# A change to a kernel

A Trainium2 kernel in Tile for eight cores. Each change is traced through the code before it is run; then its result is given, and at the end why.

## The reference

~~~python
import numpy as np
import jax
import jax.numpy as jnp
def _softmax(x, axis=-1):
    return jax.nn.softmax(x, axis=axis)
def _gelu(x):
    return jax.nn.gelu(x, approximate=True)
def _silu(x):
    return jax.nn.silu(x)
def _sigmoid(x):
    return jax.nn.sigmoid(x)
def _layernorm(x, axis=-1, eps=1e-05):
    m = jnp.mean(x, axis=axis, keepdims=True)
    v = jnp.var(x, axis=axis, keepdims=True)
    return (x - m) / jnp.sqrt(v + eps)
def _scatter_add(tgt, idx, src, axis=0):
    return tgt.at[idx].add(src)
def _segment_sum(src, seg, n):
    return jax.ops.segment_sum(src, seg, n)
kernel_name = 'mk_adj_resnorm_d2_adj_r2_e969e7'
def setup_float32(seed: int=0):
    np.random.seed(seed)
    _w = jnp.asarray
    def _rec_inputs():
        import jax
        import jax.numpy as jnp
        _gk = jax.random.key(0)
        x = -0.0002928 + 1 * jax.random.normal(jax.random.fold_in(_gk, 1), (8, 1024, 128), jnp.float32)
        _w = (1.0 + jnp.arange(1024, dtype=jnp.float32)) ** (-0.5)
        _w = _w / _w.mean()
        _pij = jnp.clip(0.00195312 * _w[:, None] * _w[None, :], 0.0, 1.0)
        _a = jax.random.uniform(jax.random.fold_in(_gk, 2), (8, 1024, 1024)) < _pij
        _af = _a.astype(jnp.float32)
        adj = _af
        return (x, adj)
    x, adj = _rec_inputs()
    def _L0_gnn_setup():
        import jax, jax.numpy as jnp
        import numpy as np
        H = 128
        EPS_RENORM = 1e-10
        EPS_LN = 1e-12
        key = jax.random.key(0)
        ks = jax.random.split(key, 10)
        B, N = (8, 1024)
        hidden_state = jax.random.normal(ks[0], (B, N, H), dtype=jnp.float32)
        adjacency_matrix = jax.random.randint(ks[1], (B, N, N), 0, 2).astype(jnp.float32)
        def lin(kw, kb):
            W = jax.random.normal(kw, (H, H), dtype=jnp.float32) * (2.0 / (H + H)) ** 0.5
            bound = 1.0 / np.sqrt(H)
            b = jax.random.uniform(kb, (H,), minval=-bound, maxval=bound, dtype=jnp.float32)
            return (W, b)
        Wl, bl = lin(ks[2], ks[3])
        Ws, bs = lin(ks[4], ks[5])
        Wr, br = lin(ks[6], ks[7])
        ln_w = jnp.ones((H,), dtype=jnp.float32)
        ln_b = jnp.zeros((H,), dtype=jnp.float32)
        return {'hidden_state': hidden_state, 'adjacency_matrix': adjacency_matrix, 'Wl': Wl, 'bl': bl, 'Ws': Ws, 'bs': bs, 'Wr': Wr, 'br': br, 'ln_w': ln_w, 'ln_b': ln_b}
    _L0_gnn_all = _L0_gnn_setup()
    _L0_gnn_in = {k: v for k, v in _L0_gnn_all.items() if k in ('Wl', 'bl', 'Ws', 'bs', 'Wr', 'br', 'ln_w', 'ln_b')}
    del _L0_gnn_all
    def _L1_gnn_setup():
        import jax, jax.numpy as jnp
        import numpy as np
        B, N, C_IN, C_OUT = (8, 1024, 128, 128)
        key = jax.random.key(0)
        k1, k2, k3 = jax.random.split(key, 3)
        x = jax.random.normal(k1, (B, N, C_IN), dtype=jnp.float32)
        adj = jax.random.uniform(k2, (B, N, N), dtype=jnp.float32)
        limit = float(np.sqrt(6.0 / (C_IN + C_OUT)))
        weight = jax.random.uniform(k3, (C_IN, C_OUT), minval=-limit, maxval=limit, dtype=jnp.float32)
        bias = jnp.zeros((C_OUT,), dtype=jnp.float32)
        return {'x': x, 'adj': adj, 'weight': weight, 'bias': bias}
    _L1_gnn_all = _L1_gnn_setup()
    _L1_gnn_in = {k: v for k, v in _L1_gnn_all.items() if k in ('weight', 'bias')}
    del _L1_gnn_all
    return {'x': x, 'adj': adj, 'L0_gnn_Wl': _L0_gnn_in['Wl'], 'L0_gnn_bl': _L0_gnn_in['bl'], 'L0_gnn_Ws': _L0_gnn_in['Ws'], 'L0_gnn_bs': _L0_gnn_in['bs'], 'L0_gnn_Wr': _L0_gnn_in['Wr'], 'L0_gnn_br': _L0_gnn_in['br'], 'L0_gnn_ln_w': _L0_gnn_in['ln_w'], 'L0_gnn_ln_b': _L0_gnn_in['ln_b'], 'L1_gnn_weight': _L1_gnn_in['weight'], 'L1_gnn_bias': _L1_gnn_in['bias']}
def reference_float32(x, adj, L0_gnn_Wl, L0_gnn_bl, L0_gnn_Ws, L0_gnn_bs, L0_gnn_Wr, L0_gnn_br, L0_gnn_ln_w, L0_gnn_ln_b, L1_gnn_weight, L1_gnn_bias):
    import jax
    import jax.numpy as jnp
    def _L0_gnn_ref(hidden_state, adjacency_matrix, Wl, bl, Ws, bs, Wr, br, ln_w, ln_b):
        import jax, jax.numpy as jnp
        import numpy as np
        H = 128
        EPS_RENORM = 1e-10
        EPS_LN = 1e-12
        B, N, Hd = hidden_state.shape
        temper = Hd ** 0.5
        u = jnp.einsum('bnh,bmh->bnm', hidden_state, hidden_state) / temper
        scores = jax.nn.softmax(u, axis=-1)
        delta = scores * adjacency_matrix
        att = delta / (jnp.sum(delta, axis=2, keepdims=True) + EPS_RENORM)
        i = jnp.arange(N)[:, None]
        j = jnp.arange(N)[None, :]
        att_left = jnp.where(j > i, att, 0.0)
        att_self = jnp.where(j == i, att, 0.0)
        att_right = jnp.where(j < i, att, 0.0)
        h_left = hidden_state @ Wl.T + bl
        h_self = hidden_state @ Ws.T + bs
        h_right = hidden_state @ Wr.T + br
        ctx = jnp.einsum('bnm,bmh->bnh', att_left, h_left) + jnp.einsum('bnm,bmh->bnh', att_self, h_self) + jnp.einsum('bnm,bmh->bnh', att_right, h_right)
        mu = jnp.mean(ctx, axis=-1, keepdims=True)
        var = jnp.mean((ctx - mu) ** 2, axis=-1, keepdims=True)
        o = ln_w * ((ctx - mu) / jnp.sqrt(var + EPS_LN)) + ln_b
        return jax.nn.relu(o)
    def _L1_gnn_ref(x, adj, weight, bias):
        import jax, jax.numpy as jnp
        import numpy as np
        B, N, C_IN, C_OUT = (8, 1024, 128, 128)
        d_inv_sqrt = (jnp.sum(adj, axis=-1) + 1e-05) ** (-0.5)
        adj_norm = d_inv_sqrt[..., :, None] * adj * d_inv_sqrt[..., None, :]
        support = jnp.einsum('bni,io->bno', x, weight)
        return jnp.einsum('bnm,bmo->bno', adj_norm, support) + bias
    x = _layernorm(x + _L0_gnn_ref(x, adj, L0_gnn_Wl, L0_gnn_bl, L0_gnn_Ws, L0_gnn_bs, L0_gnn_Wr, L0_gnn_br, L0_gnn_ln_w, L0_gnn_ln_b), axis=-1)
    x = _layernorm(x + _L1_gnn_ref(x, adj, L1_gnn_weight, L1_gnn_bias), axis=-1)
    return x
_drawn_inputs = setup_float32
def setup_float32(seed=0):
    import zlib
    import numpy as np
    out = dict(_drawn_inputs(seed))
    spreads = {'L0_gnn_ln_w': (1.0, 0.2), 'L0_gnn_ln_b': (0.0, 0.1), 'L1_gnn_bias': (0.0, 0.1)}
    factors = {'L0_gnn_bl': 3.313, 'L0_gnn_bs': 8.0}
    for name, (base, spread) in spreads.items():
        noise = np.random.default_rng([zlib.crc32(name.encode()), seed]).standard_normal(out[name].shape)
        drawn = base * np.exp(spread * noise) if base else spread * noise
        out[name] = jnp.asarray(drawn.astype(out[name].dtype))
    for name, factor in factors.items():
        out[name] = (out[name] * factor).astype(out[name].dtype)
    return out
def setup_inputs():
    return {k: jnp.asarray(v).astype(jnp.bfloat16) for k, v in setup_float32(0).items()}
def reference(**inputs):
    out = reference_float32(**{k: v.astype(jnp.float32) for k, v in inputs.items()})
    return jax.tree.map(lambda v: v.astype(jnp.bfloat16), out)
~~~

## The kernel

This version passes the check below.

~~~python
from concourse import mybir
from concourse.libnrt import PhysicalAddress, get_dma_mask_from_physical, logical_to_physical_core_id
BF = mybir.dt.bfloat16
F32 = mybir.dt.float32
I32 = mybir.dt.int32
AF = mybir.ActivationFunctionType
ALU = mybir.AluOpType
ET = mybir.EngineType
SCALE = 128.0 ** -0.5
Z_LIMIT_BITS = 0x53000000
def input_shard_spec():
    c = ("core_a", "core_b", "hbm")
    return {"x": (c, None, None), "adj": (c, None, None)}
BOOST = {
    "d1": 2.3, "Pb3": -3.8, "E20": -1.3, "Sp3": -6.2, "ep": -1.7, "Xb0": 1.1, "Xb2": -1.8, "h7":
    -5.8, "E21": -1.4, "Z3": -5.5, "res3": -3.7, "bd0": 7.3, "bd1": 6.4, "pm3": -0.5, "pm2": -4.5,
    "res0": -7.3, "bd2": 0.4, "res1": 4.4, "Z1": 1.1, "Pb1": -3.0, "deg2": -4.9, "hc4": -0.4, "rr2":
    -2.0, "Pc2": -4.2, "wt": -1.5, "ry2": 3.3, "X00": -4.1, "deg0": 4.2, "res2": -0.4, "Pb0": -3.1,
    "Xb1": -7.9, "X01": 1.9, "h2": 5.5, "Z0": -7.4, "xb2": -7.6, "xb0": 0.5, "var1": 6.2, "g51":
    0.5, "gw3": 6.8, "hc1": 6.4, "xb3": 4.3, "g31": 6.5, "g40": 3.3, "g10": 3.3, "E11": -0.9, "g41":
    -1.3, "g20": 1.2, "y2": -7.5, "g30": 0.9, "var3": -0.3, "ln1": 4.0, "Pa0": -1.3, "st1": -3.8,
    "E00": 2.8, "Sp2": 1.7, "cB0": 6.9, "xb1": 4.6, "g42": -0.4, "g73": -5.7, "had1": -0.2, "g23":
    0.5, "g43": 1.3, "tt2": -0.2, "g32": -2.0, "r20": -1.8, "X11": 3.6, "ep1": -0.4, "hc6": 3.1,
    "g50": 2.0, "r2": -1.9, "g22": 0.8, "rr": 1.6, "h5": -0.2, "r3": -0.8, "vl": -4.9, "Sp1": -1.5,
    "Pc3": 1.7, "g21": -1.0, "Pb2": -4.1, "g63": 1.0, "Pc1": -0.9, "had2": -1.1, "r21": -1.5, "hc0":
    2.3, "X21": -3.3, "g53": -1.7, "hc7": -0.1, "sq1": -7.6, "g60": 1.3, "E10": 2.0, "g01": -1.6,
    "var2": 2.6, "r23": -6.5, "o1": 1.1, "deg1": 1.0, "var0": 2.0, "cA3": -4.2, "Pa2": 3.2, "B":
    0.4, "gw": -5.0, "g12": -4.3, "gw2": -4.9, "d3": 1.9, "ry1": 1.9, "Pa1": -1.6, "rs1": 1.7,
    "rr3": 0.3, "g11": -0.7, "o2": 4.6, "g70": 5.5, "X30": 0.1, "tt1": 1.2, "h3": 0.9, "E01": 6.4,
    "g02": 1.8, "G0": 6.8, "Xb3": -5.6, "Pc0": 1.1, "o0": -0.4, "gw1": 1.2, "h0": 2.0, "zd3": 0.6,
    "cB3": -6.1, "cA1": -7.7, "st3": 3.4, "y1": 0.9, "X20": 1.7, "ln3": 0.9, "sq2": 1.9, "X31": 0.3,
    "deg3": -0.1, "zd2": -1.9, "hc5": -1.3, "Sp0": -3.0
}
class Planner:
    def __init__(self, slots):
        self.items, self.by, self.slots, self.goal = [], {}, slots, {}
    def add(self, name, eng, dur, fn, deps=(), alloc=None, free=None, at=0.0):
        self.by[name] = len(self.items)
        self.items.append((name, eng, dur, fn, tuple(deps), alloc, free, at))
    def lat(self, d, i):
        a, b = self.items[d][1], self.items[i][1]
        if a == b:
            return 0.0 if a == "PE" else 0.14
        return 0.16 if a in ("ACT", "DVE") else 0.2
    def order(self, boost=()):
        n = len(self.items)
        deps = [[self.by[d] for d in it[4]] for it in self.items]
        prio = [it[2] + self.goal.get(it[0], -6.0 if self.goal else 0.0) for it in self.items]
        for i in reversed(range(n)):
            for d in deps[i]:
                assert d < i, (self.items[i][0], self.items[d][0])
                prio[d] = max(prio[d], self.items[d][2] + self.lat(d, i) + prio[i])
        for name, v in dict(boost).items():
            if name in self.by:
                prio[self.by[name]] += v
        end, start, free_at = {}, {}, {}
        clock = {it[1]: 0.0 for it in self.items}
        slots = {k: [(0.0, i) for i in range(v)] for k, v in self.slots.items()}
        self.slot = {}
        todo, out = set(range(n)), []
        while todo:
            best = None
            for i in todo:
                name, eng, dur, fn, _, alloc, free, at = self.items[i]
                if any(d not in end for d in deps[i]):
                    continue
                if alloc and not slots[alloc]:
                    continue
                t = max([at, clock[eng]] + [end[d] + self.lat(d, i) for d in deps[i]])
                if alloc:
                    t = max(t, min(slots[alloc])[0])
                key = (t, -prio[i], i)
                if best is None or key < best[0]:
                    best = (key, i)
            assert best is not None, [self.items[i][0] for i in sorted(todo)]
            (t, _, _), i = best
            name, eng, dur, fn, _, alloc, free, at = self.items[i]
            if alloc:
                k = min(slots[alloc])
                slots[alloc].remove(k)
                self.slot[name] = k[1]
            start[i], end[i] = t, t + dur
            clock[eng] = t + dur
            if free:
                slots[self.items[self.by[free]][5]].append((t + dur + 0.18, self.slot[free]))
            todo.remove(i)
            out.append(i)
        out.sort(key=lambda i: (start[i], i))
        self.span = max([end[self.by[k]] + v for k, v in self.goal.items()] or end.values())
        self.start = {self.items[i][0]: start[i] for i in out}
        return [(self.items[i][0], self.items[i][3]) for i in out]
def kernel(tc, ins, outs):
    nc = tc.nc
    x, adj, out = ins["x"], ins["adj"], outs[0]
    with tc.sbuf_pool(name="sb", bufs=1) as pool, \
            tc.psum_pool(name="ps", bufs=1) as ps, \
            tc.manual_schedule(engines={ET.PE, ET.DVE, ET.Activation, ET.Pool, ET.SP}):
        def mm(dst, lhsT, rhs, start=False, **kw):
            nc.tensor.matmul(dst, lhsT=lhsT, rhs=rhs, start=start, stop=True, skip_group_check=True, **kw)
        xT = pool.tile([128, 1024], BF, name="xT")
        nc.sync.dma_start_transpose(out=xT[:].rearrange("p (o n) -> p o n", o=1), in_=x[0])
        w4 = pool.tile([128, 4, 128], BF, name="w4")
        cols = pool.tile([128, 4], BF, name="cols")
        lnw = pool.tile([128, 128], BF, name="lnw")
        lnb = pool.tile([128, 1], BF, name="lnb")
        lnbf = pool.tile([128, 2], F32, name="lnbf")
        xTb = pool.tile([128, 1024], F32, name="xTb")
        ip = pool.tile([128, 128], I32, name="ip")
        ic = pool.tile([128, 128], I32, name="ic")
        nc.gpsimd.iota(ip[:], pattern=[[0, 128]], base=0, channel_multiplier=1)
        nc.gpsimd.iota(ic[:], pattern=[[1, 128]], base=0, channel_multiplier=0)
        nc.sync.dma_start(out=w4[:, 0], in_=ins["L0_gnn_Wl"][:, :])
        nc.scalar.dma_start(out=w4[:, 1], in_=ins["L0_gnn_Ws"][:, :])
        nc.scalar.dma_start(out=w4[:, 2], in_=ins["L0_gnn_Wr"][:, :])
        nc.scalar.preload_act_table_set("natural_log_exp_and_others")
        for i, n in enumerate(["L0_gnn_bl", "L0_gnn_bs", "L0_gnn_br"]):
            nc.gpsimd.dma_start(out=cols[:, i:i + 1], in_=ins[n].rearrange("(p o) -> p o", o=1))
        adjq = []
        for q in range(4):
            t = pool.tile([128, 8, 256], BF, name=f"adjq{q}")
            nc.sync.dma_start_transpose(out=t[:], in_=adj[0, q * 256:(q + 1) * 256, :])
            adjq.append(t)
        nc.scalar.dma_start(out=w4[:, 3], in_=ins["L1_gnn_weight"][:, :])
        nc.gpsimd.dma_start(out=lnw[:], in_=ins["L0_gnn_ln_w"][:].partition_broadcast(128))
        nc.gpsimd.dma_start(out=lnb[:], in_=ins["L0_gnn_ln_b"].rearrange("(p o) -> p o", o=1))
        nc.gpsimd.dma_start(out=cols[:, 3:4], in_=ins["L1_gnn_bias"].rearrange("(p o) -> p o", o=1))
        ones = pool.tile([128, 256], BF, name="ones")
        jw = pool.tile([1, 1], F32, name="jw")
        eps5 = pool.tile([128, 1], F32, name="eps5")
        nc.vector.memset(ones[:], 1.0)
        nc.vector.memset(eps5[:], 1e-5)
        nc.vector.tensor_tensor(out=ip[:], in0=ip[:], in1=ic[:], op=ALU.bitwise_and)
        for s in (4, 2, 1):
            nc.vector.scalar_tensor_tensor(out=ip[:], in0=ip[:], scalar=s, in1=ip[:], op0=ALU.logical_shift_right, op1=ALU.bitwise_xor)
        nc.vector.tensor_scalar(out=ip[:], in0=ip[:], scalar1=1, scalar2=None, op0=ALU.bitwise_and)
        had_c = pool.tile([128, 128], BF, name="had_c")
        had_r = pool.tile([128, 128], BF, name="had_r")
        nc.vector.tensor_scalar(out=had_c[:], in0=ip[:], scalar1=-2.0, scalar2=1.0, op0=ALU.mult, op1=ALU.add)
        nc.vector.memset(had_c[:, 0:1], 0.0)
        cen = pool.tile([128, 128], BF, name="cen")
        ident = pool.tile([128, 128], BF, name="ident")
        perm = pool.tile([128, 2, 2, 128], BF, name="perm")
        zsel = pool.tile([128, 4, 128], BF, name="zsel")
        nc.gpsimd.memset(zsel[:], 0.0)
        for g in range(4):
            nc.gpsimd.memset(zsel[32 * g:32 * g + 32, g, 0:1], 1e-16 / 32)
        nc.gpsimd.memset(cen[:], -1.0 / 128)
        nc.gpsimd.affine_select(out=cen[:], in_=cen[:], pattern=[[-1, 128]], compare_op=ALU.not_equal, fill=127.0 / 128, base=0, channel_multiplier=1)
        nc.gpsimd.memset(ident[:], 0.0)
        nc.gpsimd.affine_select(out=ident[:], in_=ident[:], pattern=[[-1, 128]], compare_op=ALU.not_equal, fill=1.0, base=0, channel_multiplier=1)
        nc.gpsimd.memset(perm[:], 0.0)
        for jj in range(2):
            for k2 in range(2):
                nc.gpsimd.affine_select(out=perm[:, jj, k2], in_=perm[:, jj, k2], pattern=[[-2, 128]], compare_op=ALU.not_equal, fill=1.0, base=128 * jj - k2, channel_multiplier=1)
        wt = pool.tile([128, 3, 128], BF, name="wt")
        bias_h = pool.tile([128, 3, 128], F32, name="bias_h")
        bias_g = pool.tile([128, 128], F32, name="bias_g")
        cc2 = pool.tile([128, 2, 128], BF, name="cc2")
        t1 = pool.tile([128, 128], BF, name="t1")
        hc = pool.tile([128, 8, 3, 128], BF, name="hc")
        zpa = pool.tile([128, 4, 64], BF, name="zpa")
        r2 = pool.tile([128, 1], BF, name="r2")
        flag = pool.tile([1, 1], F32, name="flag")
        dsc = pool.tile([128, 2, 8], F32, name="dsc")
        degb = pool.tile([128, 8], BF, name="degb")
        deg = pool.tile([128, 8], F32, name="deg")
        epsd = pool.tile([128, 8], F32, name="epsd")
        bd = pool.tile([128, 8, 128], F32, name="bd")
        Eq = [pool.tile([128, 8, 256], BF, name=f"Eq{q}") for q in range(4)]
        Pq = [pool.tile([128, 8, 256], BF, name=f"Pq{q}") for q in range(4)]
        Sp = pool.tile([128, 8, 128], BF, name="Sp")
        Xb = pool.tile([128, 8, 128], BF, name="Xb")
        outq = [pool.tile([128, 2, 128], BF, name=f"outq{q}") for q in range(4)]
        Dg = pool.tile([128, 8, 128], BF, name="Dg")
        mx = pool.tile([128, 8], BF, name="mx")
        mxf = pool.tile([128, 8], F32, name="mxf")
        mc = pool.tile([128, 2], F32, name="mc")
        every = pool.tile([128, 4, 8, 256], BF, name="every")
        st = {}
        bank = {"E": [ps.tile([128, 4, 256], F32, name=f"E{i}") for i in range(2)],
                "M": [ps.tile([128, 512], F32, name=f"M{i}") for i in range(4)]}
        turn = {"E": 0, "M": 0}
        work = {}
        def psum(kind):
            turn[kind] += 1
            return bank[kind][(turn[kind] - 1) % len(bank[kind])]
        def wk(shape, dt, name):
            if name not in work:
                work[name] = [0] + [pool.tile(shape, dt, name=f"{name}{i}") for i in range(2)]
            work[name][0] ^= 1
            return work[name][1 + work[name][0]]
        warm = bank["M"][0]
        for i in range(12):
            nc.tensor.matmul(warm[:, 0:256], lhsT=ones[:, 0:128], rhs=ones[:], start=True, stop=True)
        nc.vector.tensor_copy(out=jw[:], in_=warm[0:1, 0:1])
        PL = Planner({"E": 2, "M": 4})
        REST = [((2, 7), (7, 8)), ((4, 8), (0, 2)), ((0, 4), (6, 8)), ((1, 6), (0, 1))]
        ADJ_AT = (14.8, 16.9, 19.0, 21.1)
        def tile_m(key):
            st[key] = psum("M")
            return st[key]
        def blk(q):
            return slice(2 * q, 2 * q + 2)
        def f_E(q, hh, shift=False):
            pe = psum("E")
            st["E", q, hh] = pe
            for ii in range(4):
                i = 4 * hh + ii
                mm(pe[:, ii], xT[:, i * 128:(i + 1) * 128], xT[:, q * 256:(q + 1) * 256], start=ii % 2 == 0)
                if shift:
                    for jj in range(2):
                        mm(pe[:, ii, jj * 128:(jj + 1) * 128], ones[:, 0:128], Dg[:, 2 * q + jj])
        def f_X(q, hh):
            nc.scalar.activation(Eq[q][:, 4 * hh:4 * hh + 4], st["E", q, hh][:], AF.Exp, scale=SCALE)
        def f_W():
            pw = tile_m("pw")
            for i in range(3):
                mm(pw[:, i * 128:(i + 1) * 128], w4[:, i], had_c[:], start=i == 0)
        def f_wt():
            nc.scalar.activation(wt[:], st["pw"][:, 0:384].rearrange("p (a b) -> p a b", a=3), AF.Copy, scale=1.0 / 128)
        def f_B():
            pb = tile_m("pb")
            for i in range(3):
                mm(pb[:, i * 128:(i + 1) * 128], cols[:, i:i + 1].to_broadcast([128, 128]), had_c[:], start=i == 0)
        def f_bias():
            nc.vector.tensor_scalar(out=bias_h[:], in0=st["pb"][:, 0:384].rearrange("p (a b) -> p a b", a=3), scalar1=1.0 / 128, scalar2=None, op0=ALU.mult)
            nc.vector.memset(bias_h[:, :, 0:1], 1e-6)
        def f_h(m):
            mm(tile_m(("h", m))[:, 0:384], xT[:, m * 128:(m + 1) * 128], wt[:], start=True)
        def f_hc(m):
            nc.vector.tensor_tensor(out=hc[:, m], in0=st["h", m][:, 0:384].rearrange("p (a b) -> p a b", a=3), in1=bias_h[:], op=ALU.add)
        def f_gw():
            pw2 = tile_m("pw2")
            mm(pw2[:, 0:128], w4[:, 3], cen[:], start=True)
            mm(pw2[:, 128:256], cols[:, 3:4].to_broadcast([128, 128]), cen[:])
        def f_gw1():
            nc.vector.tensor_copy(out=t1[:], in_=st["pw2"][:, 0:128])
            nc.vector.tensor_copy(out=bias_g[:], in_=st["pw2"][:, 128:256])
        def f_gw2():
            mm(st["pw2"][:, 256:384], t1[:], cen[:])
        def f_gw3():
            nc.vector.tensor_copy(out=cc2[:, 0], in_=st["pw2"][:, 256:384])
            nc.vector.tensor_copy(out=cc2[:, 1], in_=cen[:])
        def f_hadr():
            nc.vector.tensor_scalar(out=had_r[:], in0=ip[:], scalar1=-2.0, scalar2=1.0, op0=ALU.mult, op1=ALU.add)
            nc.vector.tensor_tensor(out=had_r[:], in0=had_r[:], in1=lnw[:], op=ALU.mult)
            nc.vector.memset(had_r[0:1, :], 0.0)
        def f_Z(q):
            cz = tile_m(("cz", q))
            for i in range(8):
                for g in range(4):
                    mm(cz[32 * g:32 * g + 32, 256:320], ones[:, 0:32], Eq[q][:, i, 64 * g:64 * g + 64], start=i == 0, tile_position=(0, 32 * g))
        def f_deg(q):
            for kk in range(2):
                for i in range(8):
                    mm(st["cz", q][:, 320 + kk:321 + kk], adjq[q][:, i, kk * 128:(kk + 1) * 128], ones[:, 0:1])
        def f_zd(q):
            nc.vector.tensor_copy(out=zpa[:, q], in_=st["cz", q][:, 256:320])
            nc.vector.tensor_copy(out=deg[:, blk(q)], in_=st["cz", q][:, 320:322])
        def f_d(q):
            lnd = wk([128, 2], F32, name="lnd")
            nc.scalar.activation(lnd[:], deg[:, blk(q)], AF.Ln, bias=eps5[:])
            nc.scalar.activation(dsc[:, 0, blk(q)], lnd[:], AF.Exp, scale=-0.5)
            nc.scalar.activation(dsc[:, 1, blk(q)], lnd[:], AF.Exp, scale=0.5)
        def f_bd(q):
            nc.gpsimd.tensor_copy(out=degb[:, blk(q)], in_=deg[:, blk(q)])
            nc.gpsimd.tensor_tensor(out=bd[:, blk(q)], in0=bias_g[:].unsqueeze(1).to_broadcast([128, 2, 128]), in1=dsc[:, 1, blk(q)].unsqueeze(2).to_broadcast([128, 2, 128]), op=ALU.mult)
        def f_P(q, eng, a, b):
            eng.tensor_tensor(out=Pq[q][:, a:b], in0=Eq[q][:, a:b], in1=adjq[q][:, a:b], op=ALU.mult)
        def f_pm(q):
            pm = wk([128, 3, 2, 128], BF, name="pm")
            st["pm", q] = pm
            dg = Pq[q][:, blk(q)].rearrange("p a (c b) -> p (a c) b", b=128)[:, 0::3]
            for s, (cm, op) in enumerate(((1, ALU.is_gt), (1, ALU.is_equal), (-1, ALU.is_gt))):
                nc.gpsimd.affine_select(out=pm[:, s], in_=dg, pattern=[[0, 2], [-cm, 128]], compare_op=op, fill=0.0, base=0, channel_multiplier=cm)
        def f_cA(q):
            cz = st["cz", q]
            for i in list(range(*REST[q][0])) + list(range(*REST[q][1])):
                mm(cz[:, 0:256], hc[:, i, 2 if i < 2 * q else 0], Pq[q][:, i])
        def f_cB(q):
            n0 = 2 * q
            cz, pm = st["cz", q], st["pm", q]
            mm(cz[:, 128:256], hc[:, n0, 2], Pq[q][:, n0, 128:256])
            mm(cz[:, 0:128], hc[:, n0 + 1, 0], Pq[q][:, n0 + 1, 0:128])
            for g in range(4):
                mm(cz[:, 64 * g:64 * g + 64], zsel[:, g], zpa[:, q])
            for s in range(3):
                for jj in range(2):
                    mm(cz[:, jj * 128:(jj + 1) * 128], hc[:, n0 + jj, s], pm[:, s, jj])
        def f_sq(q):
            st["sq", q] = wk([128, 256], BF, name="sq")
            nc.scalar.activation(st["sq", q][:], st["cz", q][:, 0:256], AF.Square)
        def f_var(q):
            mm(st["cz", q][:, 256:512], ones[:, 0:128], st["sq", q][:], start=True)
        def f_ln(q):
            st["lv", q] = wk([128, 256], F32, name="lv")
            nc.scalar.activation(st["lv", q][:], st["cz", q][:, 256:512], AF.Ln)
        def f_rs(q):
            st["rs", q] = wk([128, 256], F32, name="rs")
            nc.scalar.activation(st["rs", q][:], st["lv", q][:], AF.Exp, scale=-0.5)
        def f_tt(q):
            st["tt", q] = wk([128, 256], BF, name="tt")
            nc.vector.tensor_tensor(out=st["tt", q][:], in0=st["cz", q][:, 0:256], in1=st["rs", q][:], op=ALU.mult)
        def f_had(q):
            cz = st["cz", q]
            mm(cz[:, 0:256], had_r[:], st["tt", q][:], start=True)
        def f_y(q):
            st["y", q] = wk([128, 256], BF, name="yT")
            nc.vector.scalar_tensor_tensor(out=st["y", q][:], in0=st["cz", q][:, 0:256], scalar=lnbf[:, 1:2], in1=xTb[:, q * 256:(q + 1) * 256], op0=ALU.max, op1=ALU.add)
        def f_ry(q):
            ry = tile_m(("ry", q))
            for jj in range(2):
                mm(ry[:, 256 * jj:256 * jj + 256], st["y", q][:, jj * 128:(jj + 1) * 128], cc2[:], start=jj == 0)
        def f_st(q):
            ss = wk([128, 2], F32, name="ss")
            st["ss", q] = ss
            jk = wk([128, 128], BF, name="jk")
            for jj in range(2):
                nc.scalar.activation(jk[:], st["ry", q][:, 256 * jj + 128:256 * jj + 256], AF.Square, scale=128.0 ** -0.5, accum_out=ss[:, jj:jj + 1])
        def f_r2(q):
            st["r2", q] = wk([128, 2], F32, name="r2q")
            nc.scalar.activation(st["r2", q][:], st["ss", q][:], AF.Ln, bias=eps5[:])
            nc.scalar.activation(st["r2", q][:], st["r2", q][:], AF.Exp, scale=-0.5)
        def f_Sp(q):
            sc = wk([128, 2, 2], F32, name="sc")
            st["sc", q] = sc
            nc.vector.tensor_tensor(out=sc[:], in0=st["r2", q][:].unsqueeze(1).to_broadcast([128, 2, 2]), in1=dsc[:, :, blk(q)], op=ALU.mult)
            ry = st["ry", q][:].rearrange("p (a b) -> p a b", a=2)
            nc.vector.tensor_tensor(out=Sp[:, blk(q)], in0=ry[:, :, 0:128], in1=sc[:, 0].unsqueeze(2).to_broadcast([128, 2, 128]), op=ALU.mult)
        def f_Xb(q):
            for jj in range(2):
                nc.vector.scalar_tensor_tensor(out=Xb[:, 2 * q + jj], in0=st["ry", q][:, 256 * jj + 128:256 * jj + 256], scalar=st["sc", q][:, 1, jj:jj + 1], in1=bd[:, 2 * q + jj], op0=ALU.mult, op1=ALU.add)
        def f_G(g):
            t = psum("E")[:, 0:2].rearrange("p a b -> p (a b)") if g < 2 else tile_m(("gm", g))[:]
            st["G", g] = t[:, 0:256].rearrange("p (a b) -> p a b", a=2)
        def f_gcn(j, g):
            for k2 in range(2):
                mm(st["G", g][:, k2], adjq[g][:, j, k2::2], Sp[:, j], start=j == 0 and k2 == 0)
        def f_res(q):
            for k2 in range(2):
                for jj in range(2):
                    mm(st["G", q][64 * jj:64 * jj + 64, k2], perm[:, jj, k2, 64 * jj:64 * jj + 64], Xb[:, 2 * q + jj], tile_position=(0, 64 * jj))
        def f_lnb():
            nc.gpsimd.tensor_copy(out=lnbf[:, 0:1], in_=lnb[:])
            nc.gpsimd.tensor_scalar(out=lnbf[:, 1:2], in0=lnb[:], scalar1=-1.0, scalar2=None, op0=ALU.mult)
        def f_xb(q):
            k = slice(256 * q, 256 * q + 256)
            nc.gpsimd.tensor_scalar(out=xTb[:, k], in0=xT[:, k], scalar1=lnbf[:, 0:1], scalar2=None, op0=ALU.add)
        def f_rr():
            nc.vector.reduce_max(out=r2[:], in_=zpa[:], axis=mybir.AxisListType.XY)
        def f_rr2():
            st["pr"] = tile_m("pr")
            mm(st["pr"][0:1, 128:256], r2[:], ident[:], start=True)
        def f_rr3():
            nc.vector.reduce_max(out=flag[:], in_=st["pr"][0:1, 128:256], axis=mybir.AxisListType.X)
        def f_vl():
            st["unsafe"] = nc.values_load(flag[:].bitcast(I32), engines=[ET.PE, ET.DVE, ET.Activation, ET.Pool], min_val=0, max_val=0x7FFFFFFF)
        def f_ep():
            pd = tile_m("ep")
            for g in range(4):
                for k2 in range(2):
                    for jj in range(2):
                        mm(pd[:, 2 * g + k2:2 * g + k2 + 1], perm[:, jj, k2], degb[:, 2 * g + jj:2 * g + jj + 1], start=g + k2 + jj == 0)
        def f_ep1():
            nc.vector.tensor_scalar(out=epsd[:], in0=st["ep"][:, 0:8], scalar1=1e-5, scalar2=1e-5, op0=ALU.add, op1=ALU.mult)
        s3 = pool.tile([128, 8], F32, name="s3")
        r3 = pool.tile([128, 8], F32, name="r3")
        jkf = pool.tile([128, 128], BF, name="jkf")
        def sq_act(g):
            for k2 in range(2):
                k = 2 * g + k2
                nc.scalar.activation(jkf[:], st["G", g][:, k2], AF.Square, scale=128.0 ** -0.5, accum_out=s3[:, k:k + 1])
            for k in (2 * g, 2 * g + 1):
                nc.scalar.activation(r3[:, k:k + 1], s3[:, k:k + 1], AF.Ln, bias=epsd[:, k:k + 1])
            nc.scalar.activation(r3[:, blk(g)], r3[:, blk(g)], AF.Exp, scale=-0.5)
        def scale_out(g):
            nc.vector.tensor_tensor(out=outq[g][:], in0=st["G", g][:], in1=r3[:, blk(g)].unsqueeze(2).to_broadcast([128, 2, 128]), op=ALU.mult)
        def out_act(g):
            nc.scalar.activation(outq[g][:, 0], st["G", g][:, 0], AF.Copy, scale=r3[:, 2 * g:2 * g + 1])
        def out_dve(g):
            nc.vector.tensor_scalar(out=outq[g][:, 1], in0=st["G", g][:, 1], scalar1=r3[:, 2 * g + 1:2 * g + 2], scalar2=None, op0=ALU.mult)
        from functools import partial as F
        PE, ACT, DVE, POOL = "PE", "ACT", "DVE", "POOL"
        A = PL.add
        for q in range(4):
            for hh in range(2):
                A(f"E{q}{hh}", PE, 0.525, F(f_E, q, hh), at=11.85, alloc="E")
                A(f"X{q}{hh}", ACT, 0.9, F(f_X, q, hh), [f"E{q}{hh}"], free=f"E{q}{hh}")
        A("W", PE, 0.27, f_W, at=12.5, alloc="M")
        A("wt", ACT, 0.38, f_wt, ["W"], free="W")
        A("B", PE, 0.17, f_B, at=12.8, alloc="M")
        A("bias", DVE, 0.6, f_bias, ["B"], free="B")
        for m in range(8):
            A(f"h{m}", PE, 0.17, F(f_h, m), ["wt"], alloc="M")
            A(f"hc{m}", DVE, 0.48, F(f_hc, m), [f"h{m}", "bias"], free=f"h{m}")
        A("hadr", DVE, 0.6, f_hadr, at=15.0)
        A("gw", PE, 0.13, f_gw, at=15.0, alloc="M")
        A("gw1", DVE, 0.4, f_gw1, ["gw"])
        A("gw2", PE, 0.07, f_gw2, ["gw1"])
        A("gw3", DVE, 0.3, f_gw3, ["gw2"], free="gw")
        A("lnb", POOL, 0.26, f_lnb, at=15.0)
        for q in range(4):
            A(f"xb{q}", POOL, 0.75, F(f_xb, q), ["lnb"])
        hall = [f"hc{m}" for m in range(8)]
        for q in range(4):
            ex = [f"X{q}0", f"X{q}1"]
            at = ADJ_AT[q]
            A(f"Pa{q}", DVE, 0.34, F(f_P, q, nc.vector, 2 * q, 2 * q + 2), ex, at=at)
            (a, b), (c, d) = REST[q]
            A(f"Pb{q}", DVE, 0.07 + 0.134 * (b - a), F(f_P, q, nc.vector, a, b), ex, at=at)
            A(f"Pc{q}", POOL, 0.07 + 0.53 * (d - c), F(f_P, q, nc.gpsimd, c, d), ex, at=at)
            A(f"pm{q}", POOL, 1.06, F(f_pm, q), [f"Pa{q}"])
            A(f"Z{q}", PE, 0.36, F(f_Z, q), ex, alloc="M")
            A(f"deg{q}", PE, 0.38, F(f_deg, q), [f"Z{q}"], at=at)
            A(f"zd{q}", DVE, 0.2, F(f_zd, q), [f"deg{q}"])
            A(f"d{q}", ACT, 0.52, F(f_d, q), [f"zd{q}"])
            A(f"cA{q}", PE, 0.79, F(f_cA, q), [f"Pb{q}", f"Pc{q}", f"zd{q}"] + hall)
            A(f"cB{q}", PE, 0.66, F(f_cB, q), [f"cA{q}", f"pm{q}"])
            A(f"sq{q}", ACT, 0.26, F(f_sq, q), [f"cB{q}"])
            A(f"var{q}", PE, 0.13, F(f_var, q), [f"sq{q}"])
            A(f"ln{q}", ACT, 0.27, F(f_ln, q), [f"var{q}"])
            A(f"rs{q}", ACT, 0.31, F(f_rs, q), [f"ln{q}"])
            A(f"tt{q}", DVE, 0.35, F(f_tt, q), [f"rs{q}"])
            A(f"had{q}", PE, 0.13, F(f_had, q), [f"tt{q}", "hadr"])
            A(f"y{q}", DVE, 0.4, F(f_y, q), [f"had{q}", f"xb{q}"], free=f"Z{q}")
            A(f"ry{q}", PE, 0.26, F(f_ry, q), [f"y{q}", "gw3"], alloc="M")
            A(f"st{q}", ACT, 0.54, F(f_st, q), [f"ry{q}"])
            A(f"r2{q}", ACT, 0.43, F(f_r2, q), [f"st{q}"])
        for q in range(4):
            A(f"bd{q}", POOL, 0.7, F(f_bd, q), [f"d{q}", "gw1"])
            A(f"Sp{q}", DVE, 0.54, F(f_Sp, q), [f"r2{q}", f"d{q}"])
            A(f"Xb{q}", DVE, 0.53, F(f_Xb, q), [f"Sp{q}", f"bd{q}"], free=f"ry{q}")
        A("ep", PE, 0.38, f_ep, [f"bd{q}" for q in range(4)], alloc="M")
        A("ep1", DVE, 0.08, f_ep1, ["ep"], free="ep")
        A("rr", DVE, 0.34, f_rr, [f"zd{q}" for q in range(4)])
        A("rr2", PE, 0.08, f_rr2, ["rr"], alloc="M")
        A("rr3", DVE, 0.2, f_rr3, ["rr2"], free="rr2")
        A("vl", DVE, 0.4, f_vl, ["rr3"])
        for g in range(4):
            A(f"G{g}", PE, 0.0, F(f_G, g), ["X30", "X31"] if g < 2 else ["ry3", "ep", "rr2", "cA3"], alloc="E" if g < 2 else "M")
            for j in range(8):
                A(f"g{j}{g}", PE, 0.132, F(f_gcn, j, g), [f"G{g}", f"Sp{j // 2}", f"zd{g}"] + ([f"g0{g}"] if j else []))
            A(f"res{g}", PE, 0.14, F(f_res, g), [f"Xb{g}", f"g0{g}"])
        for g in range(4):
            gg = [f"g{j}{g}" for j in range(8)] + [f"res{g}", "ep1", "vl"]
            A(f"r{g}", ACT, 1.15, F(sq_act, g), gg)
            if g == 3:
                A(f"o{g}a", ACT, 0.26, F(out_act, g), [f"r{g}"])
                A(f"o{g}d", DVE, 0.2, F(out_dve, g), [f"r{g}"])
            else:
                A(f"o{g}", DVE, 0.36, F(scale_out, g), [f"r{g}"])
        for g in range(4):
            PL.goal[f"o{g}" if g < 3 else f"o{g}a"] = -1.25 * g
        order = PL.order(BOOST)
        cut = [n for n, _ in order].index("vl") + 1
        def emit(items):
            for name, fn in items:
                if name in PL.slot:
                    turn[PL.items[PL.by[name]][5]] = PL.slot[name]
                fn()
        emit(order[:cut])
        with tc.If(st["unsafe"] <= Z_LIMIT_BITS, preferred_fallthrough_block=True) as safe:
            emit(order[cut:])
        with safe.Else():
            for k in range(8):
                for c in range(2):
                    pu = psum("M")
                    mm(pu[:], xT[:, k * 128:(k + 1) * 128], xT[:, c * 512:(c + 1) * 512], start=True)
                    nc.vector.reduce_max(out=mc[:, c:c + 1], in_=pu[:], axis=mybir.AxisListType.X)
                nc.vector.reduce_max(out=mx[:, k:k + 1], in_=mc[:], axis=mybir.AxisListType.X)
                nc.vector.tensor_copy(out=mxf[:, k:k + 1], in_=mx[:, k:k + 1])
                nc.vector.tensor_scalar(out=Dg[:, k], in0=ident[:], scalar1=mxf[:, k:k + 1], scalar2=-1.0, op0=ALU.mult, op1=ALU.mult)
            f_gw()
            f_gw1()
            f_gw2()
            f_gw3()
            f_hadr()
            f_W()
            f_wt()
            f_B()
            f_bias()
            f_lnb()
            for m in range(8):
                f_h(m)
                f_hc(m)
            for q in range(4):
                for hh in range(2):
                    f_E(q, hh, True)
                    f_X(q, hh)
                f_Z(q)
                f_deg(q)
                f_zd(q)
                f_d(q)
                f_bd(q)
                f_xb(q)
                f_P(q, nc.vector, 2 * q, 2 * q + 2)
                f_P(q, nc.vector, *REST[q][0])
                f_P(q, nc.gpsimd, *REST[q][1])
                for f in (f_pm, f_cA, f_cB, f_sq, f_var, f_ln, f_rs, f_tt, f_had, f_y, f_ry, f_st, f_r2, f_Sp, f_Xb):
                    f(q)
            f_ep()
            f_ep1()
            for g in range(4):
                f_G(g)
                for j in range(8):
                    f_gcn(j, g)
                f_res(g)
                sq_act(g)
                scale_out(g)
        groups = [(0, 1, 4), (0, 4, 6), (0, 6, 8), (1, 1, 4), (1, 4, 8), (2, 1, 8), (3, 1, 8)]
        with tc.collective(replica_groups=[list(range(8))], shared_outs=[every[:]], sems=len(groups)) as cc:
            for arm in tc.SwitchCoreId([ET.Pool, ET.SP], n=256):
                rank = arm.logical % 8
                if rank:
                    tgt = logical_to_physical_core_id(arm.logical - rank, arm.node_id_4, trn_type="TRN2")
                    pa = PhysicalAddress.from_phys(tgt)
                    mask = get_dma_mask_from_physical(arm.pa.phys, tgt)
                    for (g, lo, hi), sem in zip(groups, cc.sems):
                        if lo <= rank < hi:
                            cc.remote_dma(every[:, g, rank], outq[g][:].rearrange("p a b -> p (a b)"), remote_sem=sem, pid=pa.pnc, routing_id=pa.rid, dma_engine_mask=mask)
                else:
                    cc.wait_entry_barrier(synchronizes=[])
                    done = set()
                    for (g, lo, hi), sem in zip(groups, cc.sems):
                        rows = slice(g * 256, (g + 1) * 256)
                        if g not in done:
                            nc.sync.dma_start(out=out[0, rows, :].rearrange("(p a) f -> p (a f)", a=2), in_=outq[g][:].rearrange("p a b -> p (a b)"))
                            done.add(g)
                        cc.wait_inc(sem, sum(16 if r < 4 else 8 for r in range(lo, hi)), acquire=[every[:, g, lo:hi]])
                        nc.sync.dma_start(out=out[lo:hi, rows, :].rearrange("r (p a) f -> p r (a f)", a=2), in_=every[:, g, lo:hi])
~~~

## The check

Each version is built for the chip and then run in the instruction-level simulator with its race detector on. The run must end, and the outputs must be finite and agree with the reference within bounds. A version can fail by a data race, a semaphore race, a deadlock, NaN or inf, wrong values, a read of memory that it has not written, or a refusal by the build. The simulator fills memory that was never written with NaN and refuses most reads of bytes that still belong to an earlier tile. Tile gives a tile its slot at its first write; tiles of one tag take their slots in the order in which the code first writes them, while other ready work may be reordered; a deadlock over slots is found when the kernel is built.

## Change 1, to the kernel above

~~~diff
--- before.py
+++ after.py
@@ -12,24 +12,22 @@
     c = ("core_a", "core_b", "hbm")
     return {"x": (c, None, None), "adj": (c, None, None)}
 BOOST = {
-    "d1": 2.3, "Pb3": -3.8, "E20": -1.3, "Sp3": -6.2, "ep": -1.7, "Xb0": 1.1, "Xb2": -1.8, "h7":
-    -5.8, "E21": -1.4, "Z3": -5.5, "res3": -3.7, "bd0": 7.3, "bd1": 6.4, "pm3": -0.5, "pm2": -4.5,
-    "res0": -7.3, "bd2": 0.4, "res1": 4.4, "Z1": 1.1, "Pb1": -3.0, "deg2": -4.9, "hc4": -0.4, "rr2":
-    -2.0, "Pc2": -4.2, "wt": -1.5, "ry2": 3.3, "X00": -4.1, "deg0": 4.2, "res2": -0.4, "Pb0": -3.1,
-    "Xb1": -7.9, "X01": 1.9, "h2": 5.5, "Z0": -7.4, "xb2": -7.6, "xb0": 0.5, "var1": 6.2, "g51":
-    0.5, "gw3": 6.8, "hc1": 6.4, "xb3": 4.3, "g31": 6.5, "g40": 3.3, "g10": 3.3, "E11": -0.9, "g41":
-    -1.3, "g20": 1.2, "y2": -7.5, "g30": 0.9, "var3": -0.3, "ln1": 4.0, "Pa0": -1.3, "st1": -3.8,
-    "E00": 2.8, "Sp2": 1.7, "cB0": 6.9, "xb1": 4.6, "g42": -0.4, "g73": -5.7, "had1": -0.2, "g23":
-    0.5, "g43": 1.3, "tt2": -0.2, "g32": -2.0, "r20": -1.8, "X11": 3.6, "ep1": -0.4, "hc6": 3.1,
-    "g50": 2.0, "r2": -1.9, "g22": 0.8, "rr": 1.6, "h5": -0.2, "r3": -0.8, "vl": -4.9, "Sp1": -1.5,
-    "Pc3": 1.7, "g21": -1.0, "Pb2": -4.1, "g63": 1.0, "Pc1": -0.9, "had2": -1.1, "r21": -1.5, "hc0":
-    2.3, "X21": -3.3, "g53": -1.7, "hc7": -0.1, "sq1": -7.6, "g60": 1.3, "E10": 2.0, "g01": -1.6,
-    "var2": 2.6, "r23": -6.5, "o1": 1.1, "deg1": 1.0, "var0": 2.0, "cA3": -4.2, "Pa2": 3.2, "B":
-    0.4, "gw": -5.0, "g12": -4.3, "gw2": -4.9, "d3": 1.9, "ry1": 1.9, "Pa1": -1.6, "rs1": 1.7,
-    "rr3": 0.3, "g11": -0.7, "o2": 4.6, "g70": 5.5, "X30": 0.1, "tt1": 1.2, "h3": 0.9, "E01": 6.4,
-    "g02": 1.8, "G0": 6.8, "Xb3": -5.6, "Pc0": 1.1, "o0": -0.4, "gw1": 1.2, "h0": 2.0, "zd3": 0.6,
-    "cB3": -6.1, "cA1": -7.7, "st3": 3.4, "y1": 0.9, "X20": 1.7, "ln3": 0.9, "sq2": 1.9, "X31": 0.3,
-    "deg3": -0.1, "zd2": -1.9, "hc5": -1.3, "Sp0": -3.0
+    "d1": 1.7, "Pb3": 0.8, "Sp3": 1.7, "ep": -7.0, "Xb0": 4.8, "h7": 2.0, "E21": 0.7, "res3": -0.8,
+    "bd0": -0.1, "pm2": -1.0, "res0": -1.7, "Z1": 0.6, "Pb1": -1.1, "wt": 6.4, "ry2": 5.0, "X00":
+    0.4, "res2": 7.2, "Pb0": -7.2, "Xb1": -5.8, "xb2": -1.6, "var1": -0.8, "xb3": 1.6, "g40": 0.5,
+    "g10": -0.3, "E11": -4.5, "g41": 1.9, "y2": -1.1, "var3": 1.2, "ln1": -6.3, "Pa0": -1.9, "st1":
+    -0.3, "E00": 3.0, "Sp2": -3.3, "g42": 7.9, "g73": 0.5, "had1": -1.9, "g23": -0.4, "g43": -7.7,
+    "tt2": -0.4, "g32": 2.9, "r20": 7.6, "X11": -0.1, "ep1": -1.5, "g50": 2.0, "r2": 7.5, "h5": 1.8,
+    "Pc3": 0.3, "Pb2": 0.1, "Pc1": -1.2, "had2": -0.1, "r21": 1.8, "hc0": 1.1, "X21": -3.1, "g53":
+    -1.1, "g60": 0.2, "g01": 1.2, "var2": 1.7, "r23": 0.1, "deg1": 2.8, "var0": -1.7, "cA3": 7.9,
+    "Pa2": -4.0, "g12": 1.2, "gw2": 5.2, "d3": 1.3, "rs1": -1.2, "rr3": 5.2, "g11": 0.9, "o2": 7.4,
+    "E01": 4.0, "g02": 1.2, "Pc0": 7.4, "h0": -0.9, "zd3": 0.9, "cB3": -2.0, "cA1": -5.9, "st3":
+    -1.2, "y1": 1.7, "ln3": 0.3, "sq2": 0.7, "X31": -4.6, "deg3": -5.8, "hadr": -4.4, "g13": 1.6,
+    "hc3": 0.3, "G2": -4.2, "bd3": -4.1, "y0": -0.1, "g00": -1.2, "ry0": 0.4, "y3": -1.0, "hc2":
+    -2.0, "X10": 4.5, "d0": -6.1, "Z2": -1.2, "pm1": -1.7, "G1": 0.2, "sq3": -1.5, "ry3": -1.2,
+    "h6": 2.0, "lnb": 5.8, "g62": 0.2, "cB2": 1.8, "g71": -1.3, "cB1": 1.3, "tt3": 4.0, "g72": 0.5,
+    "cA2": -1.6, "o3a": 5.9, "tt0": -6.3, "o3d": 1.2, "d2": -0.3, "pm0": 3.5, "h4": 4.2, "rs3":
+    -6.4, "g03": 1.3, "E30": -7.4
 }
 class Planner:
     def __init__(self, slots):
@@ -186,8 +184,8 @@
             return bank[kind][(turn[kind] - 1) % len(bank[kind])]
         def wk(shape, dt, name):
             if name not in work:
-                work[name] = [0] + [pool.tile(shape, dt, name=f"{name}{i}") for i in range(2)]
-            work[name][0] ^= 1
+                work[name] = [0] + [pool.tile(shape, dt, name=f"{name}_{i}") for i in range(4)]
+            work[name][0] = (work[name][0] + 1) % 4
             return work[name][1 + work[name][0]]
         warm = bank["M"][0]
         for i in range(12):
~~~

### Trace

1. The diff has two hunks.
   - `BOOST`: a new table of priority offsets. It alters only `prio` in `order`, and so the emission order, the PSUM slots chosen (2 "E" pairs, 4 "M" banks) and the place of `cut`.
   - `wk`: scratch names go from two tiles, `f"{name}{i}"`, to four, `f"{name}_{i}"`, rotated modulo 4. Names touched: lnd, pm, sq, lv, rs, tt, yT, ss, jk, r2q, sc.

2. Rotation by hand. `work[name] = [0] + [...]` has indices 0 to 4. The calls set the counter to 1, 2, 3, 0 and return `work[name][1 + counter]`, which is list index 2, 3, 4, 1, or tiles `_1`, `_2`, `_3`, `_0`. Index 5 never occurs. In the planned body each name is requested once per q, so four calls use four distinct tiles.

3. Can a tile be overwritten before its reader is emitted? `st["pm", q]` is written by `f_pm` and read by `f_cB`; `st["sc", q]` by `f_Sp` and `f_Xb`; `st["r2", q]` by `f_r2` and `f_Sp`. With two tiles this would depend on the third q's write being emitted after the first q's last read. With four, no reuse occurs in the planned path. In Else another four calls reuse the tiles, but each q runs there from `f_E` to `f_Xb` before the next. This closes for every order the table can give.

4. Space and names. Two extra copies of each scratch add about 2 × (1536 + 512 + 1024 + 1024 + 512 + 512 + 256 + small) ≈ 11 KiB per partition. The large existing items (adjq, Eq, Pq and every at 16 KiB each, plus about 40 KiB of others) leave the sum near 120 KiB, well below the roughly 208 KiB usable by the Trainium skill's SBUF page. No other tile has an underscore-digit name.

5. Does any consumer rely on the old order instead of a dependency? `f_cB` reads `Pq[q]` rows n0 and n0+1: Pa is a dep of pm, which is a dep of cB. It reads zpa: zd precedes cA, which precedes cB. `f_bd` reads deg, dsc and bias_g: deps d and gw1. `f_Sp` reads dsc: dep d. `f_y` reads lnbf and xTb: xb, after lnb. `f_had` reads had_r: dep hadr. `sq_act` reads epsd: dep ep1. `f_ep` reads degb: all four bd. Every read has an emitted writer, since the sort is by start and each dependent starts no earlier than the dep's end. The zero-length G items tie with g items, but the index breaks the tie with G first.

6. PSUM flags under new interleavings. In a cz bank, `f_Z` starts at i = 0 in all four quadrants. The deg columns 320 and 321 and then the cA columns 0:256 follow without start, and overwrite cleared bits. `f_var` starts only after sq and clears bits, not data, as the Trainium skill's PSUM page states, so tt still reads columns 0:256. For G, `g0{g}` carries the only start and is a dep of g1 to g7 and of res. Other groups sit in other slots. Engine sharing of a bank is serialized by Tile.

7. Slot reuse. `y{q}` frees Z's bank, and no later item reads that cz. `Xb{q}` frees ry, its last reader. A freed slot is offered at end + 0.18, so the next owner is emitted after the freeing item. `emit` sets `turn` to the slot and `psum` returns `bank[slot]`. This closes.

8. Can the greedy planner run dry on "E"? G0 and G1 take E slots after X30 and X31 and never return them. If E11 were still waiting, both slots would be gone. The table gives E11 -4.5 and E30 -7.4. Paths from all E items reach the same g0 sinks through Sp, so base priorities are close and E30 is the lowest. E items waiting on the same slot have the same t, so E30 goes last. X30 follows it, so all eight E items have been placed before G0 is eligible. The margin is 2.9, larger than path differences of a few tenths. It closes for practical values, though not by an explicit dependency.

9. Can it run dry on "M"? Trouble needs four Z banks held before all h items, since y needs cA, which needs every hc. Z3 follows eight exps of 0.9 on ACT, X30 and X31 among them, so no earlier than about 19.6. W starts near 12.9 (after E00 and E01), B near 13.1, wt soon after, and hc takes 8 × 0.48 on DVE. The h items compete from about 14 on and cycle banks about once per µs, so all are allocated before Z3. B precedes any h because h waits for wt. Could h take all four banks before B? No: B's t is the smaller.

10. End of "M". G2 and G3 wait for ry3, ep, rr2 and cA3; ep implies every zd and so every Z allocated. Z and ry banks are freed by y and Xb, and Xb needs no further bank. Two banks therefore remain for any late ry. No cycle results.

11. The cut. vl loses its -4.9, so it may be emitted earlier and more work falls inside the If. Does Else need something left inside the If? Else reruns gw, hadr, W, B, lnb, h, E, Z, deg, d, bd, xb, P and everything to `scale_out`; its remaining inputs (xT, ip, zsel, perm, ident and adjq among them) precede the plan. A scratch tile `_0` may be first written inside the If. outq, s3 and r3 are written first there as well, because r{g} depends on vl, and outq is then read after the join. The Else arm writes its scratch before reading it, and in the planned path each reader is emitted after its writer, whether that writer stands before the If or inside it.

12. Engine legality: no instruction changes engine, operand or shape. The collective block reads outq after both arms and its semaphore counts are untouched.

13. Weighing. The riskiest new access is reordered scratch such as pm or sc, closed by `(work[name][0] + 1) % 4` over four q. Second is the E slot order, held by E30's -7.4. No fault was found; the forecast is a pass, with a remaining risk of a planner assertion at build.

Verdict before the run: it passes the check (chance of passing: 88 in 100).

### Result

The version passed the check.

## Why change 1 passed

A near version gave wrong values:

~~~text
AssertionError: relative error 2.174103e-01 > 2e-2
assert 0.21741026907302666 < 0.02
~~~

From that version to this one:

~~~diff
--- before.py
+++ after.py
@@ -185,6 +185,6 @@
         def wk(shape, dt, name):
             if name not in work:
-                work[name] = [0] + [pool.tile(shape, dt, name=f"{name}{i}") for i in range(2)]
-            work[name][0] ^= 1
+                work[name] = [0] + [pool.tile(shape, dt, name=f"{name}_{i}") for i in range(4)]
+            work[name][0] = (work[name][0] + 1) % 4
             return work[name][1 + work[name][0]]
         warm = bank["M"][0]
~~~

The place where this version could most easily break is the scratch that `wk` hands out while the new `BOOST` table reorders the items. The planner tracks only `deps` and PSUM slots; no item waits for a scratch tile's earlier reader. The near version had the same table but rotated two tiles with `^= 1`, so q and a later q shared a tile. Where a third request is emitted before the first tile's last reader, for example a later `f_pm` before `f_cB` of an earlier q, or a later `f_r2` before `f_Sp`, the reader in program order gets the other q's values. Tile orders those accesses as written, so there is no race, only finite wrong numbers: the message gives a relative error of 2.174103e-01 against 2e-2.

Here `range(4)` tiles and `(work[name][0] + 1) % 4` give each of the four planned calls its own tile, whatever the emission order. The Else arm reuses them, but runs each q from its requests to its last reads. Which scratch name collided in the near version is not shown. The rule comes from the code; the message shows only that the two-tile form fails.

On a chip. No chip run of this version is shown, and a pass in the simulator leaves that open.

The trace in hindsight. The forecast was right. Step 3 decided it: it names the reuse that two tiles would allow and closes it with four. Step 2's rotation recounts correctly: list indices 2, 3, 4, 1. Step 4's "sum near 120 KiB" holds: adjq, Eq, Pq and every are 16 KiB each, 64 KiB together, and the others, with four copies of scratch, come to about 55 KiB. Its "about 40 KiB of others" is somewhat low, since the existing others with two copies of scratch come to about 45 KiB; the 11 KiB increase stands. Steps 8 and 9 rested on estimated priorities and times rather than on a run of the planner. The pass settles both: the assertion on `best` did not fire, so neither "E" nor "M" ran dry.

To carry over. When a planner's emission order changes, check for each rotated scratch tile whether a later request can be emitted before an earlier tile's last reader; a rotation as long as the number of planned requests closes this.
